# Pacing of the GpSimd row scatters into the expert lists, with a completion wait before each scatter

A Trainium2 kernel in raw Bass, reviewed for correctness before it was run.

## The reference

~~~python
import numpy as np
import jax
import jax.numpy as jnp
def _softmax(x, axis=-1):
    return jax.nn.softmax(x, axis=axis)
def _gelu(x):
    return jax.nn.gelu(x, approximate=True)
def _silu(x):
    return jax.nn.silu(x)
def _sigmoid(x):
    return jax.nn.sigmoid(x)
def _layernorm(x, axis=-1, eps=1e-05):
    m = jnp.mean(x, axis=axis, keepdims=True)
    v = jnp.var(x, axis=axis, keepdims=True)
    return (x - m) / jnp.sqrt(v + eps)
def _scatter_add(tgt, idx, src, axis=0):
    return tgt.at[idx].add(src)
def _segment_sum(src, seg, n):
    return jax.ops.segment_sum(src, seg, n)
kernel_name = 'mk_seq_preln_d1_jaxref_r8_ceba30'
def setup_inputs(seed: int=0):
    np.random.seed(seed)
    _w = jnp.asarray
    def _L0_attn_setup():
        import jax, jax.numpy as jnp
        import numpy as np
        H = 16
        EPS_DEN = 1e-06
        def _decay_scan(x, decay, init):
            xT = jnp.moveaxis(x, 2, 0)
            def step(s, xt):
                s = decay * s + xt
                return (s, s)
            _, ys = jax.lax.scan(step, init, xT)
            return jnp.moveaxis(ys, 0, 2)
        def _phi(z):
            return jax.nn.elu(z) + 1.0
        def _reference_tuple_inner(x, w_qkv, w_out, decay_param):
            B, T, Hid = x.shape
            D = Hid // H
            qkv = x @ w_qkv
            q, k, v = jnp.split(qkv, 3, axis=-1)
            def to_bhtd(t):
                return t.reshape(B, T, H, D).transpose(0, 2, 1, 3)
            q = _phi(to_bhtd(q))
            k = _phi(to_bhtd(k))
            v = to_bhtd(v)
            decay = jax.nn.sigmoid(decay_param).reshape(1, H, 1)
            init = jnp.zeros((B, H, D), dtype=x.dtype)
            running_kv = _decay_scan(k * v, decay, init)
            running_ksum = _decay_scan(k, decay, init)
            den = jnp.clip(jnp.sum(q * running_ksum, axis=-1, keepdims=True), EPS_DEN, None)
            out = q * running_kv / den
            out = out.transpose(0, 2, 1, 3).reshape(B, T, Hid) @ w_out
            new_kv = running_kv[:, :, -1, :]
            new_ksum = running_ksum[:, :, -1, :]
            return (out, new_kv, new_ksum)
        key = jax.random.key(seed)
        k1, k2, k3 = jax.random.split(key, 3)
        x = jax.random.normal(k1, (2, 512, 256), dtype=jnp.float32)
        w_qkv = jax.random.normal(k2, (256, 768), dtype=jnp.float32) * 0.02
        w_out = jax.random.normal(k3, (256, 256), dtype=jnp.float32) * 0.02
        decay_param = jnp.full((H,), 0.95, dtype=jnp.float32)
        return {'x': x, 'w_qkv': w_qkv, 'w_out': w_out, 'decay_param': decay_param}
    _L0_attn_in = _L0_attn_setup()
    def _L0_ffn_setup():
        import jax, jax.numpy as jnp
        import numpy as np
        B, S, H = (1, 64, 256)
        I = 192
        E = 32
        K = 4
        SCALE = 1.8
        key = jax.random.key(seed)
        ks = jax.random.split(key, 9)
        init = lambda k, shape: jax.random.normal(k, shape, jnp.float32) * (1.0 / np.sqrt(shape[-1]))
        return {'x': jax.random.normal(ks[0], (B, S, H), jnp.float32), 'router_w': init(ks[1], (E, H)), 'router_b': jnp.zeros((E,), jnp.float32), 'gate_w': init(ks[2], (E, I, H)), 'up_w': init(ks[3], (E, I, H)), 'down_w': init(ks[4], (E, H, I)), 'shared_gate_w': init(ks[5], (I, H)), 'shared_up_w': init(ks[6], (I, H)), 'shared_down_w': init(ks[7], (H, I))}
    _L0_ffn_in = _L0_ffn_setup()
    _d = {'L0_attn_x': _L0_attn_in['x'], 'L0_attn_w_qkv': _L0_attn_in['w_qkv'], 'L0_attn_w_out': _L0_attn_in['w_out'], 'L0_attn_decay_param': _L0_attn_in['decay_param'], 'L0_ffn_router_w': _L0_ffn_in['router_w'], 'L0_ffn_router_b': _L0_ffn_in['router_b'], 'L0_ffn_gate_w': _L0_ffn_in['gate_w'], 'L0_ffn_up_w': _L0_ffn_in['up_w'], 'L0_ffn_down_w': _L0_ffn_in['down_w'], 'L0_ffn_shared_gate_w': _L0_ffn_in['shared_gate_w'], 'L0_ffn_shared_up_w': _L0_ffn_in['shared_up_w'], 'L0_ffn_shared_down_w': _L0_ffn_in['shared_down_w']}
    _x0 = _d['L0_attn_x']
    _d['L0_attn_x'] = jax.random.normal(jax.random.fold_in(jax.random.key(seed), 1), (8, 512, 256), dtype=_x0.dtype)
    del _x0
    return _d
def reference(L0_attn_x, L0_attn_w_qkv, L0_attn_w_out, L0_attn_decay_param, L0_ffn_router_w, L0_ffn_router_b, L0_ffn_gate_w, L0_ffn_up_w, L0_ffn_down_w, L0_ffn_shared_gate_w, L0_ffn_shared_up_w, L0_ffn_shared_down_w):
    def _L0_attn_ref(x, w_qkv, w_out, decay_param):
        import jax, jax.numpy as jnp
        import numpy as np
        H = 16
        EPS_DEN = 1e-06
        def _decay_scan(x, decay, init):
            xT = jnp.moveaxis(x, 2, 0)
            def step(s, xt):
                s = decay * s + xt
                return (s, s)
            _, ys = jax.lax.scan(step, init, xT)
            return jnp.moveaxis(ys, 0, 2)
        def _phi(z):
            return jax.nn.elu(z) + 1.0
        def _reference_tuple_inner(x, w_qkv, w_out, decay_param):
            B, T, Hid = x.shape
            D = Hid // H
            qkv = x @ w_qkv
            q, k, v = jnp.split(qkv, 3, axis=-1)
            def to_bhtd(t):
                return t.reshape(B, T, H, D).transpose(0, 2, 1, 3)
            q = _phi(to_bhtd(q))
            k = _phi(to_bhtd(k))
            v = to_bhtd(v)
            decay = jax.nn.sigmoid(decay_param).reshape(1, H, 1)
            init = jnp.zeros((B, H, D), dtype=x.dtype)
            running_kv = _decay_scan(k * v, decay, init)
            running_ksum = _decay_scan(k, decay, init)
            den = jnp.clip(jnp.sum(q * running_ksum, axis=-1, keepdims=True), EPS_DEN, None)
            out = q * running_kv / den
            out = out.transpose(0, 2, 1, 3).reshape(B, T, Hid) @ w_out
            new_kv = running_kv[:, :, -1, :]
            new_ksum = running_ksum[:, :, -1, :]
            return (out, new_kv, new_ksum)
        return _reference_tuple_inner(x, w_qkv, w_out, decay_param)[0]
    def _L0_ffn_ref(x, router_w, router_b, gate_w, up_w, down_w, shared_gate_w, shared_up_w, shared_down_w):
        import jax, jax.numpy as jnp
        import numpy as np
        B, S, H = (1, 64, 256)
        I = 192
        E = 32
        K = 4
        SCALE = 1.8
        b, s, h = x.shape
        xf = x.reshape(-1, h).astype(jnp.float32)
        logits = xf @ router_w.T + router_b
        top_vals, top_idx = jax.lax.top_k(logits, K)
        rw = jax.nn.softmax(top_vals, axis=-1) * SCALE
        combine = jnp.einsum('tke,tk->te', jax.nn.one_hot(top_idx, E, dtype=xf.dtype), rw)
        g = jax.nn.silu(jnp.einsum('th,eih->tei', xf, gate_w))
        u = jnp.einsum('th,eih->tei', xf, up_w)
        routed = jnp.einsum('tei,ehi,te->th', g * u, down_w, combine)
        sg = jax.nn.silu(xf @ shared_gate_w.T)
        su = xf @ shared_up_w.T
        shared = sg * su @ shared_down_w.T
        return (routed + shared).reshape(b, s, h)
    x = L0_attn_x
    x = x + _L0_attn_ref(_layernorm(x, axis=-1), L0_attn_w_qkv, L0_attn_w_out, L0_attn_decay_param)
    x = x + _L0_ffn_ref(_layernorm(x, axis=-1), L0_ffn_router_w, L0_ffn_router_b, L0_ffn_gate_w, L0_ffn_up_w, L0_ffn_down_w, L0_ffn_shared_gate_w, L0_ffn_shared_up_w, L0_ffn_shared_down_w)
    return x
_drawn_inputs = setup_inputs
def setup_inputs(seed=0):
    import zlib
    import numpy as np
    out = dict(_drawn_inputs(seed))
    spreads = {'L0_attn_decay_param': (0.949999988079071, 0.6), 'L0_ffn_router_b': (0.0, 0.1)}
    factors = {'L0_attn_w_qkv': 3.524, 'L0_attn_w_out': 3.43}
    for name, (base, spread) in spreads.items():
        noise = np.random.default_rng([zlib.crc32(name.encode()), seed]).standard_normal(out[name].shape)
        drawn = base * np.exp(spread * noise) if base else spread * noise
        out[name] = jnp.asarray(drawn.astype(out[name].dtype))
    for name, factor in factors.items():
        out[name] = (out[name] * factor).astype(out[name].dtype)
    return out
~~~

## The kernel before

This version passed the check below.

Parts that the change does not touch are left out, as marked.

~~~python
import concourse.bass as bass
from concourse import mybir
from contextlib import ExitStack
def moe_block(nc, x, w_qkv, w_out, decay_param, router_w, router_b, gate_w, up_w, down_w,
              shared_gate_w, shared_up_w, shared_down_w, w_late, out):
    f32, f16, i32, u32 = mybir.dt.float32, mybir.dt.float16, mybir.dt.int32, mybir.dt.uint32
    ALU = mybir.AluOpType
    ACT = mybir.ActivationFunctionType
    AX = mybir.AxisListType
    P = 128
    NB, S, H = x.shape
    T = NB * S
    NT = T // P
    TS = S // P
    HC = H // P
    HEADS = decay_param.shape[0]
    D = H // HEADS
    E, I, _ = gate_w.shape
    K = 4
    LN_EPS = 1e-5
    DEN_EPS = 1e-6
    IC = I - P
    GU = 2 * I
    GUW = HC * 2 * GU
    DNW = 4 * H
    EW = GUW + DNW
    NE = E + 1
    PREP = 3
    EARLY = PREP * NB
    ROUTED = T * K // P + E - 1
    TILES = NT + ROUTED
    ROUND = 4
    DEEP = 16
    XG = 7
    BATCH = 8
    LISTED = (ROUTED + BATCH - 1) // BATCH * BATCH
    CAP = T + P
    ROW = 2 * H + 32
    ID_AT, SHARE_AT, EXP_AT = 2 * H, 2 * H + 8, 2 * H + 16
    SCALE = 1.8
    xv = x.rearrange("b (j p) h -> b p j h", p=P)
    ctx = ExitStack()
    with ctx:
        def sb(name, shape, dt):
            return ctx.enter_context(nc.sbuf_tensor(name, shape, dt))
        def ps(name, shape, dt=f32):
            return ctx.enter_context(nc.psum_tensor(name, shape, dt))
        def sem(name):
            return ctx.enter_context(nc.semaphore(name))
        ACCS = 3
        xrow = nc.dram_tensor("xrow_scratch", [T, ROW // 2], f32, kind="Internal").ap()
        xlist = nc.dram_tensor("xlist_scratch", [E * CAP, ROW // 2], f32, kind="Internal").ap()
        acc = [nc.dram_tensor(f"acc{n}_scratch", [T + P, H], f32, kind="Internal").ap() for n in range(ACCS)]
# ... lines 54 to 57 left out
        pad_block = nc.dram_tensor("pad_scratch", [P, ROW // 2], f32, kind="Internal").ap()
# ... lines 59 to 61 left out
        W = sb("W", [P, NE * EW], f16)
        LATE = (NE - EARLY) * EW // 2
        late = W[:, EARLY * EW:NE * EW].bitcast(f32)
        ARENA = 8448
        arena = sb("arena", [P, ARENA], f32)[:, :]
        def carver(region, size):
            at = [0]
            def carve(words):
                a = at[0]
                at[0] += words
                assert at[0] <= size, (at[0], size)
                return region[:, a:at[0]]
            return carve
        carve = carver(late, LATE)
        xnT = carve(HC * S).rearrange("p (c t) -> p c t", c=HC)
# ... lines 77 to 103 left out
        STAGES = 2
        PART_AT = [0, GU, 2 * GU, 2 * GU + 2 * H]
        PARTS = len(PART_AT) - 1
# ... lines 107 to 115 left out
        STAGED = PREP * (3 * H + HC * (I + IC))
# ... lines 117 to 141 left out
        one16 = sb("one16", [P, 1], f16)
        ones16 = one16[:, :].to_broadcast([P, P])
        one = sb("one", [P, 1], f32)
        tiles_i = idx8[:, :, :].rearrange("p j k -> p (j k)").bitcast(i32)
        owner = sb("owner", [P, 2], f32)
        first = sb("first", [P, 2], f32)
        first_row = sb("first_row", [P, 2], f32)
        picks = sb("picks", [P, TS * K * E], f16)
        taken = sb("taken", [P, TS, E], f16)
        paired = logits[:, :, :].rearrange("p j e -> p (j e)").bitcast(f16).rearrange("p (j k e) -> p j k e", j=TS, k=2)
        seen = [sb(f"seen{n}", [P, TS, E], f16) for n in range(2)]
        rank = sb("rank", [P, TS * K], f32)
        dest = sb("dest", [P, K * NT], i32)
        LISTS = 4
        list_row = [sb(f"list_row{n}", [P, ROW // 2], f32) for n in range(LISTS)]
        pad_row = list_row[0][:, :]
        payload = sb("payload", [P, TS * (ROW // 2 - H)], f32)[:, :].rearrange("p (j w) -> p j w", j=TS)
        ids = payload[:, :, 0:1].bitcast(i32)
        shares = payload[:, :, SHARE_AT // 2 - H:SHARE_AT // 2 - H + K]
        row_experts = payload[:, :, EXP_AT // 2 - H:EXP_AT // 2 - H + K]
        share_sum = sb("share_sum", [P, TS], f32)
        mhalf = sb("mhalf", [P, TS], f32)
        stats = [sb(f"stats{n}", [P, TS, 6], f32) for n in range(2)]
        mv = [sb(f"mv{n}", [P, TS, 2], f32) for n in range(2)]
        vare = [sb(f"vare{n}", [P, TS], f32) for n in range(2)]
        rstd = [sb(f"rstd{n}", [P, TS], f32) for n in range(2)]
        headsel = x1_sb[0:HEADS, 1, :]
        ones_row = x1_sb[0:1, 2, 0:P]
        rw_nat = x1_sb[0:E, 0, :]
        rb_row = x1_sb[0:1, 3, 0:E]
        psT = [ps(f"psT{n}", [P, 512]) for n in range(3)]
        psK = ps("psK", [P, S])
        psQ = ps("psQ", [P, S])
        psV = ps("psV", [P, S])
        psD = ps("psD", [P, 2, S])
        psX = [psT[0][:, 0:H].bitcast(f16), psT[1][:, 0:H].bitcast(f16)]
        psG = [psK, psQ]
        psN = [psK, psQ]
        psA = [bank[:, 0:3 * P // 2].bitcast(f16) for bank in (psV, psT[2])]
        psY = [psD[:, 0, 0:H], psD[:, 1, 0:H]]
        consts_loaded = sem("consts_loaded")
        wattn_loaded = sem("wattn_loaded")
        x_loaded = [sem(f"x_loaded{n}") for n in range(2)]
        residual_loaded = sem("residual_loaded")
        wstage_loaded = [sem(f"wstage_loaded{q}") for q in range(PREP)]
        minus_made = sem("minus_made")
        x1_stored = sem("x1_stored")
        xrow_stored = sem("xrow_stored")
        setup_pool = sem("setup_pool")
        consts_made = sem("consts_made")
        setup_mm = sem("setup_mm")
        setup_act = sem("setup_act")
        setup_dve = sem("setup_dve")
        ln_stats = [sem(f"ln_stats{n}") for n in range(2)]
        ln_aggr = [sem(f"ln_aggr{n}") for n in range(2)]
        ln_vare = [sem(f"ln_vare{n}") for n in range(2)]
        ln_rstd = [sem(f"ln_rstd{n}") for n in range(2)]
        ln_less, ln_shift = sem("ln_less"), sem("ln_shift")
        xn_ready = sem("xn_ready")
        xn_transposed = sem("xn_transposed")
        xnT_ready = sem("xnT_ready")
        k_ready, q_ready, v_ready = sem("k_ready"), sem("q_ready"), sem("v_ready")
        k_acted, q_acted = sem("k_acted"), sem("q_acted")
        kphi_done, kv_done, ksum_done = sem("kphi_done"), sem("kv_done"), sem("ksum_done")
        qphi_done, kvsum_done = sem("qphi_done"), sem("kvsum_done")
        qks_done, qks_made, qkv_done = sem("qks_done"), sem("qks_made"), sem("qkv_done")
        den_ready = sem("den_ready")
        den_clipped, den_inverted = sem("den_clipped"), sem("den_inverted")
        rden_spread, rden_turned = sem("rden_spread"), sem("rden_turned")
        attn_done = sem("attn_done")
        proj_ready = sem("proj_ready")
        x1_done = sem("x1_done")
        xn2_ready = sem("xn2_ready")
        hi_done = sem("hi_done")
        split_done = sem("split_done")
        xn2_transposed = sem("xn2_transposed")
        xT2_ready = sem("xT2_ready")
        logits_ready = sem("logits_ready")
        logits_done = sem("logits_done")
        top_done = sem("top_done")
        topi_done = sem("topi_done")
        prep_transposed = sem("prep_transposed")
        prep_hi = sem("prep_hi")
        prep_less = sem("prep_less")
        prep_lo = sem("prep_lo")
        ids_made, route_made = sem("ids_made"), sem("route_made")
        share_shifted, share_exp, share_done = sem("share_shifted"), sem("share_exp"), sem("share_done")
        exps_done, picks_made, taken_done, seen_done = sem("exps_done"), sem("picks_made"), sem("taken_done"), sem("seen_done")
        rank_ready, picks_ranked, rank_done, dest_done = sem("rank_ready"), sem("picks_ranked"), sem("rank_done"), sem("dest_done")
        pay_stored = sem("pay_stored")
        list_loaded = [sem(f"list_loaded{n}") for n in range(LISTS)]
        rows_listed = [sem(f"rows_listed{n}") for n in range(LISTS)]
        dump_stored, zeros_made, zeros_stored = sem("dump_stored"), sem("zeros_made"), sem("zeros_stored")
        chain = sem("chain")
        counts_ready, counts_kept, pads_made, pad_stored, pads_listed = sem("counts_ready"), sem("counts_kept"), sem("pads_made"), sem("pad_stored"), sem("pads_listed")
        owner_done, owner_turned, tables_done = sem("owner_done"), sem("owner_turned"), sem("tables_done")
        late_loaded = [[sem(f"late_loaded{n}_{p}") for p in range(PARTS)] for n in range(STAGES)]
        late_hi, late_lo = sem("late_hi"), sem("late_lo")
        xg_loaded = [sem(f"xg_loaded{c}") for c in range(XG)]
        y_kept = [sem(f"y_kept{c}") for c in range(ROUND)]
        y_stored = [sem(f"y_stored{c}") for c in range(ROUND)]
        x_turned, xT_done, share_picked, token_copied = sem("x_turned"), sem("xT_done"), sem("share_picked"), sem("token_copied")
        gu_ready, silu_done, a_done = sem("gu_ready"), sem("silu_done"), sem("a_done")
        a_hi_done, a_split = sem("a_hi_done"), sem("a_split")
        a_turned, aT_done = sem("a_turned"), sem("aT_done")
        y_ready, y_done = sem("y_ready"), sem("y_done")
        sums_loaded = [sem(f"sums_loaded{b}") for b in range(NB)]
        pairs_added, sums_added, out_stored = sem("pairs_added"), sem("sums_added"), sem("out_stored")
        block = ctx.enter_context(nc.Block())
        def shared_tile(t):
            return 0 <= t < NT
        def routed_tile(t):
            return NT <= t < TILES
        def a_tile(t):
            return 0 <= t < TILES
        def listed(j):
            return rows_listed[j % LISTS], 16 * K * (j // LISTS + 1)
        LIST_FROM = [0, 0, 0] + [4 + 13 * n for n in range(NB - 2)] + [89]
        FETCHED = [(LIST_FROM[b] + 7) // K for b in range(NB + 2)]
        PADDED = [E * max(b - 1, 0) // (NB - 2) for b in range(NB + 1)]
        def y_sent(t):
            if shared_tile(t):
                return y_kept[t % ROUND], 16 * (t // ROUND + 1)
            return y_stored[t % ROUND], 16 * ((t - NT) // ROUND + 1)
        class Step:
            def __init__(self, b):
                self.b = b
                self.past, self.before, self.now, self.after = 2 <= b, 1 <= b <= NB, b < NB, b < NB - 1
        def steps(do):
            for b in range(NB + 1):
                do(Step(b))
        def wait_apart(eng, semaphore, value):
            eng.wait_ge(semaphore, value)
            nc.vector.memset(carrier[:, :], 0.0)
        BANK = {("prep", 0): 2, ("prep", 1): 0, ("prep", 2): 1, ("rank", 0): 2, ("prep", 3): 0, ("prep", 4): 1, ("prep", 5): 2,
                ("xn2", 0): 0, ("xn2", 1): 1, ("xn2", 2): 2, ("xn2", 3): 0, ("prep", 6): 2, ("prep", 7): 0, ("prep", 8): 1}
        ORDER = list(BANK)
        def bank_at(kind, n):
            return BANK[kind, n]
        def bank_of(kind, n):
            return psT[bank_at(kind, n)]
        def rank_bank(b):
            return psV if b < NB - 2 else bank_of("rank", 0)
        def evacuated(kind, n, b):
            if kind == "rank":
                return picks_ranked, b - 1
            if kind == "prep":
                return prep_lo, 9 * b + n + 1
            return xT2_ready, TS * (b - 1) + n + 1
        def there(kind, st):
            return {"rank": st.b >= NB, "prep": st.now, "xn2": st.before}[kind]
        def wait_bank(eng, kind, n, st):
            at = ORDER.index((kind, n))
            for b in range(st.b, -1, -1):
                for other in reversed(ORDER[:at] if b == st.b else ORDER):
                    if there(other[0], Step(b)) and bank_at(*other) == bank_at(kind, n):
                        eng.wait_ge(*evacuated(*other, b))
                        return
        def load_expert(eng, b, q):
            e = PREP * b + q - 1
            gate, up, down = (shared_gate_w, shared_up_w, shared_down_w) if e < 0 else (gate_w[e], up_w[e], down_w[e])
            for src, dst in ((gate[0:P], gu_nat[:, q, 0]), (gate[P:I], gu_nat[0:IC, q, 1]),
                             (up[0:P - IC], gu_nat[IC:P, q, 1]), (up[P - IC:I], gu_nat[:, q, 2]),
                             (down.rearrange("(c p) i -> p c i", p=P), dn_nat[:, q, :, 0:I]),
                             (down[:, P:I].rearrange("(c p) i -> p c i", p=P), dn_nat[:, q, :, I:I + IC])):
                eng.dma_start(dst, src).then_inc(wstage_loaded[q], 16)
        def staged(b):
            return 16 * 6 * (b + 1)
        LATE_N = NE - EARLY
        IN_LAST_PASS = STAGES * PARTS
        def late_part(t):
            k = t - 2 - (t - 2) // 4
            return divmod(IN_LAST_PASS + k, PARTS) if 2 <= t and t % 4 != 1 and IN_LAST_PASS + k < PARTS * LATE_N else None
        WS = 256.0
        @block.sync
        def _(sp):
            row_at = [[sp.alloc_register(f"row_at{half}_{n}") for n in range(BATCH)] for half in range(2)]
            row_of = [0] * TILES
            def rows_of(batch):
                sp.load(row_at[batch % 2], row_i[0:1, BATCH * batch:BATCH * (batch + 1)])
                for n, r in enumerate(row_at[batch % 2][0:ROUTED - BATCH * batch]):
                    row_of[NT + BATCH * batch + n] = sp.snap(r, min_val=0, max_val=E * CAP - P)
            def load_late(n, p):
                if n >= STAGES:
                    sp.wait_ge(late_lo, PARTS * (n - STAGES) + p + 1)
                sp.dma_start(stage[n % STAGES][p], w_late[n][:, PART_AT[p]:PART_AT[p + 1]]).then_inc(late_loaded[n % STAGES][p], 16)
            def load_tile(t):
                c = t % XG
                if t >= XG:
                    sp.wait_ge(x_turned, t - XG + 1)
                    if routed_tile(t - XG):
                        sp.wait_ge(share_picked, t - XG - NT + 1)
                if shared_tile(t):
                    sp.dma_start(xg_words[c][:, 0:H], xrow_tiles[t][:, 0:H]).then_inc(xg_loaded[c], 16)
                else:
                    if t == NT:
                        for j in range(NT - LISTS, NT):
                            sp.wait_ge(*listed(j))
                        sp.wait_ge(pads_listed, 16 * E)
                    if (t - NT) % BATCH == 0:
                        rows_of((t - NT) // BATCH)
                    sp.dma_start(xg_words[c], xlist[bass.ds(row_of[t], P)]).then_inc(xg_loaded[c], 16)
            sp.dma_start(x_sb[0], xv[0]).then_inc(x_loaded[0], 16)
            sp.dma_start(wqkv_sb, w_qkv.rearrange("(c p) n -> p c n", p=P)).then_inc(wattn_loaded, 16)
            sp.dma_start(x_sb[1], xv[1]).then_inc(x_loaded[1], 16)
            for q in range(PREP):
                load_expert(sp, 0, q)
            sp.wait_ge(zeros_made, 1)
            for b in range(NB):
                sp.dma_start(acc_v[2][b], row_words).then_inc(zeros_stored, 16)
            sp.dma_start(acc[2][T:T + P], row_words[:, 0]).then_inc(zeros_stored, 16)
            def store_payload(b):
                sp.wait_ge(ids_made, b + 1)
                sp.wait_ge(share_done, b + 1)
                sp.dma_start(xrow_v[b][:, :, H:ROW // 2], payload).then_inc(pay_stored, 16)
            FIRST = XG
            def load_list(j):
                if j >= LISTS:
                    sp.wait_ge(*listed(j - LISTS))
                if j == 0:
                    sp.wait_ge(pad_stored, 16)
                sp.wait_ge(xrow_stored, 16 * (j // TS + 1))
                sp.wait_ge(pay_stored, 16 * (j // TS + 1))
                sp.dma_start(list_row[j % LISTS][:, :], xrow_tiles[j]).then_inc(list_loaded[j % LISTS], 16)
            def step(st):
                b = st.b
                if b >= 3:
                    for j in range(FETCHED[b], FETCHED[b] + 2):
                        load_list(j)
                if st.after:
                    sp.wait_ge(prep_transposed, 9 * b + 3)
# ... lines 373 to 380 left out
                        load_tile(t)
                if st.before:
                    sp.wait_ge(x1_done, 2 * b)
                    sp.dma_start(x1_v[b - 1], x1_sb).then_inc(x1_stored, 16)
                if st.after:
                    sp.wait_ge(prep_transposed, 9 * b + 6)
                    load_expert(sp, b + 1, 1)
                if st.past:
                    store_payload(b - 2)
                if st.before:
                    sp.wait_ge(split_done, 2 * b)
                    sp.dma_start(xrow_v[b - 1][:, :, 0:H], row_words).then_inc(xrow_stored, 16)
                if st.now:
                    if not st.before:
                        sp.wait_ge(setup_mm, 1)
                    sp.dma_start(x1_sb, xv[b]).then_inc(residual_loaded, 16)
                if b == 1:
                    sp.wait_ge(pads_made, 1)
                    sp.dma_start(pad_block, pad_row).then_inc(pad_stored, 16)
                    sp.wait_ge(pad_stored, 16)
                if 1 <= b < NB - 1:
                    for e in range(PADDED[b], PADDED[b + 1]):
                        sp.dma_start(xlist_e[e, 0:P], pad_block).then_inc(pads_listed, 16)
                if b >= 2:
                    for j in range(FETCHED[b] + 2 if b >= 3 else 0, FETCHED[b + 1]):
                        load_list(j)
                if st.after:
                    sp.wait_ge(prep_transposed, 9 * b + 9)
                    load_expert(sp, b + 1, 2)
                if b == 0:
                    for n in range(2):
                        sp.dma_start(acc[n][T:T + P], x[0, 0:P]).then_inc(dump_stored, 16)
            steps(step)
            AHEAD = XG - 1
            for t in range(TILES + ROUND):
                if AHEAD <= t + AHEAD < TILES and t + AHEAD >= FIRST:
                    load_tile(t + AHEAD)
                if t < STAGES:
                    for p in range(PARTS):
                        load_late(STAGES + t, p)
                if t == 9:
                    store_payload(NB - 1)
                if t % 5 in (0, 2) and FETCHED[NB + 1] + t // 5 * 2 + t % 5 // 2 < NT:
                    load_list(FETCHED[NB + 1] + t // 5 * 2 + t % 5 // 2)
                if shared_tile(t - 3):
                    sp.wait_ge(y_done, t - 2)
                    sp.dma_start(acc1_tiles[t - 3], y_sb[(t - 3) % ROUND]).then_inc(y_kept[(t - 3) % ROUND], 16)
                if late_part(t - 2) and late_part(t - 2)[0] + STAGES < LATE_N:
                    n, p = late_part(t - 2)
                    load_late(n + STAGES, p)
            for c in range(ROUND):
                sp.wait_ge(*y_sent(TILES - ROUND + c))
            for b in range(NB):
                for n in range(ACCS):
                    sp.dma_start(sums[b][n], acc_v[n][b]).then_inc(sums_loaded[b], 16)
            for b in range(NB):
                sp.wait_ge(sums_added, b + 1)
                sp.dma_start(out_v[b], sums[b][0]).then_inc(out_stored, 16)
            sp.wait_ge(out_stored, 16 * NB)
        def w_halves(e, part):
            off = 2 * part * GU if part < HC else GUW
            width = GU if part < HC else 2 * H
            return W[:, e * EW + off:e * EW + off + width], W[:, e * EW + off + width:e * EW + off + 2 * width], width
        @block.gpsimd
        def _(pool):
            nc.gpsimd.memset(ident32[:, :], 0.0).then_inc(setup_pool, 1)
            nc.gpsimd.memset(row_words, 0.0).then_inc(zeros_made, 1)
            nc.gpsimd.memset(headsel, 0.0).then_inc(setup_pool, 1)
            nc.gpsimd.memset(ones_row, 1.0).then_inc(consts_made, 1)
            nc.gpsimd.memset(mhalf[:, :], -0.5).then_inc(consts_made, 1)
            pool.wait_ge(setup_pool, 2)
            nc.gpsimd.affine_select(out=ident32[:, :], in_=ident32[:, :], compare_op=ALU.not_equal, fill=1.0,
                                    base=0, pattern=[[-1, P]], channel_multiplier=1).then_inc(consts_made, 1)
            hv = headsel.rearrange("p (h d) -> p h d", d=D)
            nc.gpsimd.affine_select(out=hv, in_=hv, compare_op=ALU.not_equal, fill=1.0,
                                    base=0, pattern=[[-1, HEADS], [0, D]], channel_multiplier=1).then_inc(consts_made, 1)
            pool.wait_ge(consts_made, 4)
            nc.gpsimd.tensor_copy(ident16[:, :], ident32[:, :]).then_inc(consts_made, 1)
            nc.gpsimd.iota(iota_i, [[1, E]], base=0, channel_multiplier=0).then_inc(setup_pool, 1)
            nc.gpsimd.iota(tiles_i[:, 0:2], [[P, 2]], base=0, channel_multiplier=1).then_inc(setup_pool, 1)
            nc.gpsimd.memset(before[:, :], 1.0).then_inc(setup_pool, 1)
            nc.gpsimd.memset(payload, 0.0).then_inc(route_made, 1)
            nc.gpsimd.memset(one16[:, :], 1.0).then_inc(route_made, 1)
            nc.gpsimd.memset(one[:, :], 1.0).then_inc(route_made, 1)
            nc.gpsimd.memset(seen[0][:, :, :], 1 / TS).then_inc(route_made, 1)
            pool.wait_ge(setup_pool, 5)
            nc.gpsimd.tensor_copy(iota_e[:, :], iota_i).then_inc(route_made, 1)
            nc.gpsimd.tensor_copy(row[:, :], tiles_i[:, 0:2]).then_inc(route_made, 1)
            nc.gpsimd.affine_select(out=before[:, :], in_=before[:, :], compare_op=ALU.is_ge, fill=0.0,
                                    base=-1, pattern=[[1, P]], channel_multiplier=-1).then_inc(route_made, 1)
            nc.gpsimd.memset(pad_row, 0.0).then_inc(setup_pool, 1)
            pool.wait_ge(setup_pool, 6)
            nc.gpsimd.iota(pad_row[:, ID_AT // 2:ID_AT // 2 + 1].bitcast(i32), [[0, 1]], base=T, channel_multiplier=1).then_inc(pads_made, 1)
            def k_sum_product(b):
                pool.wait_ge(qphi_done, HC * b + 1)
                pool.wait_ge(ksum_done, HC * b + 1)
                nc.gpsimd.tensor_tensor(qks[0], qphi[0], ksum[0], ALU.mult).then_inc(qks_done, 1)
            def kv_sum_product(b, c):
                pool.wait_ge(kvsum_done, HC * b + c + 1)
                nc.gpsimd.tensor_tensor(kvsum[c], qphi[c], kvsum[c], ALU.mult).then_inc(qkv_done, 1)
            def root(n, b):
                pool.wait_ge(ln_vare[n], b + 1)
                if n == 0 and b >= 1:
                    pool.wait_ge(xn_ready, TS * b)
                nc.gpsimd.tensor_tensor(rstd[n][:, :], vare[n][:, :], mhalf[:, :], ALU.pow).then_inc(ln_rstd[n], 1)
                if n == 0:
                    pool.wait_ge(ln_less, b + 1)
                    pool.wait_ge(ln_rstd[0], b + 1)
                    nc.gpsimd.tensor_tensor(shift, less, rstd[0][:, :], ALU.mult).then_inc(ln_shift, 1)
            def list_rows(a, z):
                for n in range(a, z):
                    j = n // K
                    if n % K == 0:
                        pool.wait_ge(list_loaded[j % LISTS], 16 * (j // LISTS + 1))
                        pool.wait_ge(dest_done, j // TS + 1)
                    nc.gpsimd.indirect_dma_start(xlist[:, :], bass.IndirectOffsetOnAxis(ap=dest[:, n:n + 1], axis=0),
                                                 list_row[j % LISTS][:, :], None).then_inc(rows_listed[j % LISTS], 16)
            def number_rows(b):
                if b >= 1:
                    pool.wait_ge(pay_stored, 16 * b)
                nc.gpsimd.iota(ids, [[P, TS], [0, 1]], base=P * TS * b, channel_multiplier=1).then_inc(ids_made, 1)
            def step(st):
                b = st.b
                def list_some(a, z):
                    if b >= 2:
                        list_rows(min(LIST_FROM[b] + a, LIST_FROM[b + 1]), min(LIST_FROM[b] + z, LIST_FROM[b + 1]))
                if st.past:
                    number_rows(b - 2)
                if b >= 3:
                    list_some(0, 2)
                if st.after:
                    root(0, b + 1)
                if b >= 3:
                    list_some(2, 6)
                if st.now:
                    k_sum_product(b)
                if st.before:
                    root(1, b - 1)
                if b >= 3:
                    list_some(6, 11)
                if st.now:
                    kv_sum_product(b, 0)
                if b >= 3:
                    list_some(11, 12)
                if st.now:
                    kv_sum_product(b, 1)
                list_some(12 if b >= 3 else 0, 20)
            root(0, 0)
            steps(step)
            number_rows(NB - 1)
            list_rows(LIST_FROM[NB + 1], K * NT)
            pool.wait_ge(x1_stored, 16 * NB)
            pool.wait_ge(dump_stored, 16 * 2)
            pool.wait_ge(zeros_stored, 16 * (NB + 1))
            for t in range(NT - ROUND, NT):
                pool.wait_ge(*y_sent(t))
            for t in range(NT, TILES):
                pool.wait_ge(token_copied, t - NT + 1)
                pool.wait_ge(y_done, t + 1)
                if t - ACCS >= NT:
                    pool.wait_ge(*y_sent(t - ACCS))
                nc.gpsimd.indirect_dma_start(acc[t % ACCS][:, :], bass.IndirectOffsetOnAxis(ap=token[:, (t - NT) % DEEP:(t - NT) % DEEP + 1], axis=0),
                                             y_sb[t % ROUND], None, compute_op=ALU.add).then_inc(y_stored[t % ROUND], 16)
        @block.scalar
        def _(act):
            act.dma_start(decay_in[:, :], decay_param.rearrange("(h o) -> h o", o=1)).then_inc(consts_loaded, 16)
            act.dma_start(rb_row, router_b.rearrange("(o e) -> o e", o=1)).then_inc(consts_loaded, 16)
            act.dma_start(rw_nat, router_w).then_inc(consts_loaded, 16)
            act.dma_start(wout_sb, w_out.rearrange("(c p) n -> p c n", p=P)).then_inc(wattn_loaded, 16)
            act.wait_ge(setup_mm, 1)
            nc.scalar.activation(decay[:, :], psT[0][:, 0:HC], ACT.Exp, scale=-1.0).then_inc(setup_act, 1)
            nc.scalar.activation(head_sums, psT[1][:, 0:P].rearrange("p (h d) -> p h d", d=D)[:, :, 0], ACT.Copy).then_inc(setup_act, 1)
            nc.scalar.activation(rb[:, :], psV[:, 0:E], ACT.Copy).then_inc(setup_act, 1)
            nc.scalar.activation(rwT[:, :, 0, :], psD[:, 0, 0:HC * E].rearrange("p (c e) -> p c e", c=HC), ACT.Copy).then_inc(setup_act, 1)
            nc.scalar.activation(minus16, ident32[:, :], ACT.Copy, scale=-1 / WS).then_inc(minus_made, 1)
            def act_tile(t):
                if t == 0:
                    share_out(NB - 1)
                if a_tile(t):
                    act.wait_ge(gu_ready, t + 1)
                    if t >= 1:
                        act.wait_ge(a_done, t)
                    nc.scalar.activation(gate, psG[t % 2][:, 0:I], ACT.Silu, scale=1 / WS).then_inc(silu_done, 1)
                if a_tile(t - 1):
                    u = (t - 1) % 2
                    act.wait_ge(a_turned, t)
                    nc.scalar.activation(aT[u].rearrange("p n t -> p (n t)"), psA[u], ACT.Copy).then_inc(aT_done, 1)
                if a_tile(t):
                    act.wait_ge(a_done, t + 1)
                    nc.scalar.activation(halves[t % 2][:, 0:I], act32[t % 2], ACT.Copy).then_inc(a_hi_done, 1)
                if a_tile(t - 2):
                    if t == 2:
                        act.wait_ge(xrow_stored, 16 * NB)
                    act.wait_ge(y_ready, t - 1)
                    if t - 2 >= ROUND:
                        act.wait_ge(*y_sent(t - 2 - ROUND))
                    if routed_tile(t - 2):
                        act.wait_ge(share_picked, t - 2 - NT + 1)
                        nc.scalar.activation(y_sb[(t - 2) % ROUND], psY[t % 2], ACT.Copy, scale=share[:, (t - 2 - NT) % DEEP:(t - 2 - NT) % DEEP + 1]).then_inc(y_done, 1)
                    else:
                        nc.scalar.activation(y_sb[(t - 2) % ROUND], psY[t % 2], ACT.Copy, scale=1 / WS).then_inc(y_done, 1)
                if late_part(t):
                    if t == 2:
                        act.wait_ge(proj_ready, 2 * NB)
                        act.wait_ge(attn_done, HC * NB)
                    late_high(*late_part(t))
            def late_high(n, p):
                act.wait_ge(late_loaded[n % STAGES][p], 16 * (n // STAGES + 1))
                hi, _, _ = w_halves(EARLY + n, p)
                nc.scalar.activation(hi, stage[n % STAGES][p], ACT.Copy, scale=WS).then_inc(late_hi, 1)
            def share_out(b):
                act.wait_ge(share_shifted, b + 1)
                nc.scalar.activation(shares, shares, ACT.Exp).then_inc(share_exp, 1)
            def norm_in(b):
                act.wait_ge(ln_shift, b + 1)
                if b >= 1:
                    act.wait_ge(xn_transposed, HC * b)
                for j in range(TS):
                    nc.scalar.activation(xn[:, j], x_sb[b % 2][:, j], ACT.Identity, bias=shift[:, j:j + 1], scale=rstd[0][:, j:j + 1]).then_inc(xn_ready, 1)
            def xn_out(b):
                for c in range(HC):
                    act.wait_ge(xn_transposed, HC * b + c + 1)
                    nc.scalar.activation(xnT[:, c, :], psN[c][:, :], ACT.Copy).then_inc(xnT_ready, 1)
            def rows_hi(b, h):
                act.wait_ge(xn2_ready, TS * b + 2 * h + 2)
                nc.scalar.activation(rows[:, 2 * h:2 * h + 2, 0:H], xn2[:, 2 * h:2 * h + 2], ACT.Copy).then_inc(hi_done, 1)
            def prep_high(b, n):
                act.wait_ge(prep_transposed, 9 * b + n + 1)
                dst, _, width = w_halves(PREP * b + n // 3, n % 3)
                nc.scalar.activation(dst, bank_of("prep", n)[:, 0:width], ACT.Copy, scale=WS).then_inc(prep_hi, 1)
            def prep_low(b, n):
# ... lines 612 to 939 left out
        def _(pe):
# ... lines 941 to 1019 left out
            def weights(t, off, width, height=P):
                if shared_tile(t):
                    return W[0:height, off:off + width]
                return W[0:height, bass.ds(at_of[t] + (EW + off), width)]
            def pe_tile(t):
                if t == 0:
# ... lines 1026 to 1198 left out
_INS = ['L0_attn_x', 'L0_attn_w_qkv', 'L0_attn_w_out', 'L0_attn_decay_param', 'L0_ffn_router_w', 'L0_ffn_router_b',
        'L0_ffn_gate_w', 'L0_ffn_up_w', 'L0_ffn_down_w', 'L0_ffn_shared_gate_w', 'L0_ffn_shared_up_w', 'L0_ffn_shared_down_w']
_OUTS = [((8, 512, 256), 'float32')]
def laid_out(gate, up, down):
# ... lines 1203 to 1205 left out
    turned = down.transpose(0, 2, 1)
    return _np.concatenate([gu, turned[:, :128], _np.concatenate([turned[:, 128:], turned[:, 128:]], axis=1)], axis=2)
def kernel(**inputs):
    import numpy as _np
# ... lines 1210 to 1216 left out
    for name in _INS + ['w_late']:
        a = _np.ascontiguousarray(given[name])
        arrays[f"in_{name}_dram"] = a
        args.append(nc.dram_tensor(f"in_{name}_dram", a.shape, _mybir.dt.from_np(a.dtype), kind="ExternalInput").ap())
    for i, (shape, dtype) in enumerate(_OUTS):
        dt = _mybir.dt.from_np(_np.dtype(dtype))
        args.append(nc.dram_tensor(f"out_{i}_dram", shape, dt, kind="ExternalOutput").ap())
    moe_block(nc, *args)
    r = _run(nc, [arrays], core_ids=[0])
    got = tuple(r.results[0][f"out_{i}_dram"] for i in range(len(_OUTS)))
    return got[0]
~~~

## The change

The Pool engine scatters each 128-row token tile four times, once per chosen expert, into the per-expert lists in DRAM. The change limits how many of these indirect DMAs are outstanding: before it issues scatter `n`, the engine waits for scatter `n - 2`. A helper, `scattered(n)`, gives the semaphore and count that scatter `n` reaches. It uses the existing `rows_listed` semaphores, so no new ones are allocated.

~~~diff
--- before.py
+++ after.py
@@ -253,8 +253,11 @@
         def routed_tile(t):
             return NT <= t < TILES
         def a_tile(t):
             return 0 <= t < TILES
+        def scattered(n):
+            j = n // K
+            return rows_listed[j % LISTS], 16 * (K * (j // LISTS) + n % K + 1)
         def listed(j):
             return rows_listed[j % LISTS], 16 * K * (j // LISTS + 1)
         LIST_FROM = [0, 0, 0] + [4 + 13 * n for n in range(NB - 2)] + [89]
         FETCHED = [(LIST_FROM[b] + 7) // K for b in range(NB + 2)]
@@ -492,8 +495,10 @@
                     j = n // K
                     if n % K == 0:
                         pool.wait_ge(list_loaded[j % LISTS], 16 * (j // LISTS + 1))
                         pool.wait_ge(dest_done, j // TS + 1)
+                    if n >= 2:
+                        pool.wait_ge(*scattered(n - 2))
                     nc.gpsimd.indirect_dma_start(xlist[:, :], bass.IndirectOffsetOnAxis(ap=dest[:, n:n + 1], axis=0),
                                                  list_row[j % LISTS][:, :], None).then_inc(rows_listed[j % LISTS], 16)
             def number_rows(b):
                 if b >= 1:
~~~

## The check

The check is the build for the chip, then a run in the instruction-level simulator with its race detector on. The run must end, and the outputs must be finite and agree with the reference within bounds. The ways it can end:

A. it passes
B. a data race: two accesses to the same memory (SBUF, PSUM or DRAM) that nothing orders, a PSUM bank conflict among them
C. a semaphore race: a wait that different increments can meet, or an increment or clear that is not ordered with a wait and can change what the wait sees
D. deadlock or hang: instructions wait on each other for ever, whether the build finds the cycle, the simulator stops, or the run times out
E. NaN or inf turns up in an output or on the way
F. wrong values: finite, but they differ from the reference by more than the check allows
G. a read of memory that was never written or still holds another tile's data, or an access out of bounds
H. the build refuses the kernel: no space, an operand or instruction that the hardware rules do not allow, or a check of the builder such as low-precision accumulation
I. the chip stops the program with an error

## The review, before the run

**Scope.** The change adds one helper and one wait on the Pool queue. No buffer, shape, dtype or arithmetic changes, so new numerical faults, NaN, space problems and out-of-range accesses have no source here.

**Scatter order.** `LIST_FROM` is [0, 0, 0, 4, 17, 30, 43, 56, 69, 89]. The `list_some` slices cover each interval without gaps, and `list_rows(LIST_FROM[NB + 1], K * NT)` covers 89 to 127. So `n` runs 0 to 127 in program order, and scatter `n - 2` is always issued before the wait that names it.

**Counts.** Scatter `n = 4j + k` adds 16 to `rows_listed[j % LISTS]`. In order, the count after it is 16 * (4 * (j // 4) + k + 1), which is exactly `scattered(n)`. The value is reachable.

**Deadlock.** The new wait depends only on a DMA already issued. SP's `listed(j - LISTS)` wait in `load_list` still needs only scatters that Pool has passed. No cycle appears, and the cost is Pool time alone.

**Data hazards.** `list_row[j % LISTS]` is reloaded only after all four scatters of its previous tile, through `sp.wait_ge(*listed(j - LISTS))`. Pool then waits on `list_loaded` before reading it. Final list reads wait on `listed(j)` for the last four tiles and on `pads_listed`. Extra waiting removes no ordering.

**What each wait can be met by.** This is the doubtful place. The four scatters of one tile share one semaphore, and before the change nobody waited for fewer than all four. `listed(j)` asks for 16 * K * (j // LISTS + 1). The next tile on that semaphore cannot start until SP has seen that total, so the old wait had one meaning.

The new wait asks for partial totals:
- At `n = 2`, Pool has issued scatters 0 and 1 back to back, both incrementing `rows_listed[0]`. It then waits for `rows_listed[0] >= 16`. Nothing orders scatter 1's completion after scatter 0's, so 16 can come from scatter 0, from scatter 1, or from a mix of their engines.
- At `n = 3`, the wait is for 32 while scatters 1 and 2 are both in flight on that semaphore.
- At `n = 4`, the wait is for 48, meant for scatter 2, while scatter 3 is in flight on that semaphore.
- At `n = 5`, the wait is for 64, the full total of tile 0. Scatter 4 uses `rows_listed[1]`, so this one is sound.

Of the 126 new waits, only the 31 with `n % 4 == 1` are unambiguous. The other 95 name a count that a younger scatter can help fill.

Issue on one Pool queue does not repair this. The Trainium skill's page "DMA: Bandwidth & Descriptors" says that up to 16 engines finish a DMA independently. It warns that when two DMAs in flight share a semaphore, a wait for the first one's count may pass early. Its rule is one semaphore per in-flight slot.

The rest of the kernel follows that rule: `xg_loaded` per slot, `y_stored` per round slot, `late_loaded` per stage and part, `sums_loaded` per batch. Shared semaphores such as `pads_listed` and `zeros_stored` are waited on only at their full total.

An early pass probably would not corrupt data, because `listed` still guards reuse and reading. The values would likely stay right. A race detector that checks semaphore waits should still object, first at `n = 2` in step `b = 2`. The way to a pass is a detector that treats DMAs of one Pool queue as completing in order.

**Least trust:** `pool.wait_ge(*scattered(n - 2))` at `n = 2`.

Chances: A 0.20, B 0.03, C 0.71, D 0.02, E 0.005, F 0.01, G 0.01, H 0.01, I 0.005.

Forecast: C.

## The result

The version failed with a semaphore race.

~~~text
SemaphoreRace: Pool (I-2211) waits for semaphore $181 rows_listed0 >= 16, which can be met by Pool (I-2205) (incremented it to 16) and also by Pool (I-2208) (incremented it to 32): on hardware the wait may pass after either.
~~~

## The repair

A later version passed the same check. Against the failing version:

~~~diff
--- before.py
+++ after.py
@@ -224,19 +224,19 @@
         prep_hi = sem("prep_hi")
         prep_less = sem("prep_less")
         prep_lo = sem("prep_lo")
         ids_made, route_made = sem("ids_made"), sem("route_made")
         share_shifted, share_exp, share_done = sem("share_shifted"), sem("share_exp"), sem("share_done")
         exps_done, picks_made, taken_done, seen_done = sem("exps_done"), sem("picks_made"), sem("taken_done"), sem("seen_done")
         rank_ready, picks_ranked, rank_done, dest_done = sem("rank_ready"), sem("picks_ranked"), sem("rank_done"), sem("dest_done")
         pay_stored = sem("pay_stored")
         list_loaded = [sem(f"list_loaded{n}") for n in range(LISTS)]
-        rows_listed = [sem(f"rows_listed{n}") for n in range(LISTS)]
+        rows_listed = [sem(f"rows_listed{n}") for n in range(K)]
         dump_stored, zeros_made, zeros_stored = sem("dump_stored"), sem("zeros_made"), sem("zeros_stored")
         chain = sem("chain")
         counts_ready, counts_kept, pads_made, pad_stored, pads_listed = sem("counts_ready"), sem("counts_kept"), sem("pads_made"), sem("pad_stored"), sem("pads_listed")
         owner_done, owner_turned, tables_done = sem("owner_done"), sem("owner_turned"), sem("tables_done")
         late_loaded = [[sem(f"late_loaded{n}_{p}") for p in range(PARTS)] for n in range(STAGES)]
         late_hi, late_lo = sem("late_hi"), sem("late_lo")
         xg_loaded = [sem(f"xg_loaded{c}") for c in range(XG)]
         y_kept = [sem(f"y_kept{c}") for c in range(ROUND)]
         y_stored = [sem(f"y_stored{c}") for c in range(ROUND)]
@@ -248,23 +248,20 @@
         sums_loaded = [sem(f"sums_loaded{b}") for b in range(NB)]
         pairs_added, sums_added, out_stored = sem("pairs_added"), sem("sums_added"), sem("out_stored")
         block = ctx.enter_context(nc.Block())
         def shared_tile(t):
             return 0 <= t < NT
         def routed_tile(t):
             return NT <= t < TILES
         def a_tile(t):
             return 0 <= t < TILES
-        def scattered(n):
-            j = n // K
-            return rows_listed[j % LISTS], 16 * (K * (j // LISTS) + n % K + 1)
         def listed(j):
-            return rows_listed[j % LISTS], 16 * K * (j // LISTS + 1)
+            return [(rows_listed[k], 16 * (j + 1)) for k in range(K)]
         LIST_FROM = [0, 0, 0] + [4 + 13 * n for n in range(NB - 2)] + [89]
         FETCHED = [(LIST_FROM[b] + 7) // K for b in range(NB + 2)]
         PADDED = [E * max(b - 1, 0) // (NB - 2) for b in range(NB + 1)]
         def y_sent(t):
             if shared_tile(t):
                 return y_kept[t % ROUND], 16 * (t // ROUND + 1)
             return y_stored[t % ROUND], 16 * ((t - NT) // ROUND + 1)
         class Step:
             def __init__(self, b):
@@ -332,20 +329,20 @@
                 c = t % XG
                 if t >= XG:
                     sp.wait_ge(x_turned, t - XG + 1)
                     if routed_tile(t - XG):
                         sp.wait_ge(share_picked, t - XG - NT + 1)
                 if shared_tile(t):
                     sp.dma_start(xg_words[c][:, 0:H], xrow_tiles[t][:, 0:H]).then_inc(xg_loaded[c], 16)
                 else:
                     if t == NT:
-                        for j in range(NT - LISTS, NT):
-                            sp.wait_ge(*listed(j))
+                        for done in listed(NT - 1):
+                            sp.wait_ge(*done)
                         sp.wait_ge(pads_listed, 16 * E)
                     if (t - NT) % BATCH == 0:
                         rows_of((t - NT) // BATCH)
                     sp.dma_start(xg_words[c], xlist[bass.ds(row_of[t], P)]).then_inc(xg_loaded[c], 16)
             sp.dma_start(x_sb[0], xv[0]).then_inc(x_loaded[0], 16)
             sp.dma_start(wqkv_sb, w_qkv.rearrange("(c p) n -> p c n", p=P)).then_inc(wattn_loaded, 16)
             sp.dma_start(x_sb[1], xv[1]).then_inc(x_loaded[1], 16)
             for q in range(PREP):
                 load_expert(sp, 0, q)
@@ -354,19 +351,20 @@
                 sp.dma_start(acc_v[2][b], row_words).then_inc(zeros_stored, 16)
             sp.dma_start(acc[2][T:T + P], row_words[:, 0]).then_inc(zeros_stored, 16)
             def store_payload(b):
                 sp.wait_ge(ids_made, b + 1)
                 sp.wait_ge(share_done, b + 1)
                 sp.dma_start(xrow_v[b][:, :, H:ROW // 2], payload).then_inc(pay_stored, 16)
             FIRST = XG
             def load_list(j):
                 if j >= LISTS:
-                    sp.wait_ge(*listed(j - LISTS))
+                    for done in listed(j - LISTS):
+                        sp.wait_ge(*done)
                 if j == 0:
                     sp.wait_ge(pad_stored, 16)
                 sp.wait_ge(xrow_stored, 16 * (j // TS + 1))
                 sp.wait_ge(pay_stored, 16 * (j // TS + 1))
                 sp.dma_start(list_row[j % LISTS][:, :], xrow_tiles[j]).then_inc(list_loaded[j % LISTS], 16)
             def step(st):
                 b = st.b
                 if b >= 3:
                     for j in range(FETCHED[b], FETCHED[b] + 2):
@@ -491,21 +489,21 @@
                     pool.wait_ge(ln_rstd[0], b + 1)
                     nc.gpsimd.tensor_tensor(shift, less, rstd[0][:, :], ALU.mult).then_inc(ln_shift, 1)
             def list_rows(a, z):
                 for n in range(a, z):
                     j = n // K
                     if n % K == 0:
                         pool.wait_ge(list_loaded[j % LISTS], 16 * (j // LISTS + 1))
                         pool.wait_ge(dest_done, j // TS + 1)
                     if n >= 2:
-                        pool.wait_ge(*scattered(n - 2))
+                        pool.wait_ge(rows_listed[(n - 2) % K], 16 * ((n - 2) // K + 1))
                     nc.gpsimd.indirect_dma_start(xlist[:, :], bass.IndirectOffsetOnAxis(ap=dest[:, n:n + 1], axis=0),
-                                                 list_row[j % LISTS][:, :], None).then_inc(rows_listed[j % LISTS], 16)
+                                                 list_row[j % LISTS][:, :], None).then_inc(rows_listed[n % K], 16)
             def number_rows(b):
                 if b >= 1:
                     pool.wait_ge(pay_stored, 16 * b)
                 nc.gpsimd.iota(ids, [[P, TS], [0, 1]], base=P * TS * b, channel_multiplier=1).then_inc(ids_made, 1)
             def step(st):
                 b = st.b
                 def list_some(a, z):
                     if b >= 2:
                         list_rows(min(LIST_FROM[b] + a, LIST_FROM[b + 1]), min(LIST_FROM[b] + z, LIST_FROM[b + 1]))
~~~

## Which parts matter

Each of these was run through the same check:

- only the part of the repair at lines 233 to 233 (from `rows_listed = [sem(f"rows_listed{n}") for n in range(LISTS)]`) of the failing version: failed with a semaphore race, as before
- only the part of the repair at lines 500 to 502 (from `pool.wait_ge(*scattered(n - 2))`) of the failing version: passed the check

## Why

**The cause.** The failing version issues the four scatters of one tile on one semaphore: `.then_inc(rows_listed[j % LISTS], 16)` with `j = n // K` and `K = 4`. The new line `pool.wait_ge(*scattered(n - 2))` then asks for a part of that tile's total. `scattered(n)` returns the count that semaphore would show if scatters completed strictly in issue order, and nothing in the code enforces that order.

**How the message comes about.** `scattered(m)` yields `rows_listed[0]` with 16 only when `K * (j // LISTS) + m % K + 1` is 1 and `j % LISTS` is 0, so `m = 0` and `n = 2`. `listed` never asks for less than 64. The waiter is therefore trip `n = 2`, which runs in step `b = 2`, where `LIST_FROM` gives the range 0 to 4.

At that trip Pool has issued scatters 0 and 1, with no wait on either. In the printed code only this loop increments `rows_listed`. The first two increments of `rows_listed[0]` are thus scatter 0, to 16, and scatter 1, to 32. Those are the two increments in the message. A wait for 16 can pass after either.

By the same count, the waits with `n % 4` equal to 0, 2 or 3 have a younger scatter in flight on the same semaphore. With `n % 4 == 1`, scatter `n - 1` belongs to the next tile and uses another semaphore. The tool named only the first wait.

**What removes it.** The part at lines 500 to 502 passed alone. It moves the increment to `rows_listed[n % K]` and waits for `rows_listed[(n - 2) % K], 16 * ((n - 2) // K + 1)`.

When scatter `n` is about to be issued, only `n - 2` and `n - 1` can be outstanding, and they sit on different semaphores. The next scatter on the semaphore of `n - 2` is `n + 2`, which is issued after this wait. Only scatter `n - 2` can bring the count there. This cures the fault; it does not hide it.

**What has nothing to do with it.** Resizing the list to `range(K)` changes nothing, since `LISTS` and `K` are both 4; run alone, it failed as before. Deleting `scattered` only removes dead code.

Rewriting `listed` and its two callers is not needed to pass. With the increments moved, the old `listed(j)` waits on `rows_listed[j % LISTS]` for 64 * (j // 4 + 1). That count is reached by scatter `j % 4` of the last tile in the group of four.

This is later than needed but still sufficient for reloading `list_row`:
- For tiles early in the group, Pool's own waits on `n - 2` cover the remaining scatters.
- For the last tile, SP has passed the waits on all four semaphores in order before it reloads `list_row[3]`.
- At `t == NT` the old waits ask for 512 on each semaphore, which is all 32 tiles.

The rewritten `listed` names exactly one tile's four scatters, so a reload can start earlier. Whether that gains time was not run.

**Not settled.** Nothing shows whether the values would have been right had the check gone on, or whether limiting the scatters to two in flight helps.

## On a chip

The skill's DMA page says that a DMA's 16 engines finish independently and that two DMAs in flight on one semaphore can satisfy a wait early, so on a chip the wait at `n = 2` could pass with scatter 0 unfinished. By the printed code this would loosen only the pacing, because reloading `list_row` and reading `xlist` still wait for full totals through `listed`; no run on a chip is shown.

## The review in hindsight

The review chose C and named the exact wait. The deciding step was to ask which increments can meet each count: "Nothing orders scatter 1's completion after scatter 0's, so 16 can come from scatter 0, from scatter 1, or from a mix of their engines." Its earlier check that the count after scatter `n` is "exactly `scattered(n)`" was true and would not have found the fault alone. It counted 31 sound waits out of 126, which agrees with the arithmetic above.

One supporting claim is too broad. It says that shared semaphores "are waited on only at their full total". In the printed code `load_list` waits for running totals of `xrow_stored` and `pay_stored`. For `pay_stored` the code shows why that is safe: `number_rows` waits `16 * b` before the iota that allows the next `store_payload`, so one store is in flight at a time. The question at each wait is whether a DMA that the count is not meant to cover can be in flight on that semaphore while one that it is meant to cover has not finished; a running total raises it as much as a partial one.

## What to carry to other kernels

When a change adds a wait on an existing DMA semaphore, list every DMA that may be in flight on it at that point. If more than one is, a partial count does not say which has finished, even when all were issued in order from one queue. To keep a window of outstanding DMAs, rotate the semaphore with the DMA's own number so that two in the window never share one; here four semaphores indexed by `n % K` served a window of two. Then recheck the older waits on those semaphores, because their counts now mean something else.
